# A change to a kernel

A Trainium2 kernel in raw Bass. Each change is traced through the code before it is run; then its result is given, and at the end why.

## The inputs

From the reference program:

~~~python
kernel_name = 'mk_conv_attn_hybrid_d2_conv_nchw768_r4_b6fe8a'
~~~

The reference program's inputs, by name, type and shape:

~~~text
x: float32 [4, 192, 16, 16]
L0_conv_w1: float32 [2, 8, 24, 24]
L0_conv_b1: float32 [2, 8, 24]
L0_conv_w2: float32 [2, 8, 24, 24]
L0_conv_b2: float32 [2, 8, 24]
L1_attn_w_qkv: float32 [192, 576]
L1_attn_b_qkv: float32 [576]
L1_attn_w_proj: float32 [192, 192]
L1_attn_b_proj: float32 [192]
L1_ffn_w_gate: float32 [192, 16]
L1_ffn_expert_bias: float32 [16]
L1_ffn_wg: float32 [16, 192, 384]
L1_ffn_wu: float32 [16, 192, 384]
L1_ffn_wd: float32 [16, 384, 192]
L1_ffn_swg: float32 [192, 384]
L1_ffn_swu: float32 [192, 384]
L1_ffn_swd: float32 [384, 192]
~~~

## The kernel

This version passes the check below. Parts that the changes do not touch are left out, as marked.

~~~python
from contextlib import ExitStack
import numpy as np
import concourse.bass as bass
from concourse import mybir
F32 = mybir.dt.float32
BF16 = mybir.dt.bfloat16
F16 = mybir.dt.float16
F32R = mybir.dt.float32r
I32 = mybir.dt.int32
U32 = mybir.dt.uint32
ALU = mybir.AluOpType
ACT = mybir.ActivationFunctionType
AX = mybir.AxisListType
B, C, H, W = 4, 192, 16, 16
N = H * W
TOK = B * N
NT = TOK // 128
CH = C // 2
WF = W // 2 + 1
MODES = H * WF
MA = 80
MB = MODES - MA
BLK = 24
GC = 2 * BLK
GROUPS = C // GC
IM = 64
LAMBDA = 0.01
HEADS, HD = 12, 16
HPT = HEADS // 2
SCALE = HD ** -0.5
E, TOPK, FF = 16, 2, 384
FC = FF // 128
TILE = 128
TILES = (TOK * TOPK + E * (TILE - 1)) // TILE
SLOTS = TILES * TILE
GU = 2 * 2 * FF
DN = FC * C
EXTRA = 11300
LATE = 14
EPS = 1e-5
HALVES = (range(0, NT // 2), range(NT // 2, NT))
NORM_PARTS = (range(0, NT - 2), range(NT - 2, NT))
WQ = 4 * 128 + C
BIAS_SET = 5
MEMBER_STEP = 5 + 2 * NT + 3
def constants():
# ... lines 47 to 59 left out
    f = np.concatenate([
        forward.reshape(2, 128, 2 * MODES).transpose(1, 0, 2).reshape(128, -1),
        np.eye(128),
        np.tile(np.arange(128), (128, 1)),
# ... lines 64 to 66 left out
        np.tile(128 * np.arange(32), (128, 1)),
    ], 1).astype(np.float32)
    before = (p[:, None] < p[None, :]) * 1.0
# ... lines 70 to 72 left out
F_FWD = 0
F_IDENT = F_FWD + 2 * 2 * MODES
F_IOTA = F_IDENT + 128
F_INV = F_IOTA + 128
F_TOKEN = F_INV + 3 * N
F_MASK = F_TOKEN + NT * TOPK
F_TILE0 = F_MASK + HPT
F_ALL = F_TILE0 + 32
def program(nc, a, out):
    ctx = ExitStack()
    with ctx:
        def sb(name, shape, dt=F32):
            return ctx.enter_context(nc.sbuf_tensor(name, shape, dt))
        def sem(name):
            return ctx.enter_context(nc.semaphore(name))
        xhat_rows = nc.dram_tensor("xhat_rows", [TOK, C], F32).ap()
        slot_rows = nc.dram_tensor("slot_rows", [SLOTS, C], F32).ap()
# ... lines 90 to 98 left out
        before, ones, upto = cb[:, 0:128], cb[:, 128:256], cb[0:E, 256:256 + E]
        down_all = sb("down_all", [128, E * DN])
        shared_gu = sb("shared_gu", [128, GU])
# ... lines 102 to 104 left out
        with nc.sbuf_tensor("rounded", [128, E * GU + EXTRA], F32R) as rounded:
            pass
        main = sb("main", [128, E * GU + EXTRA])
        at = [(E - LATE) * GU]
        def carve(cols, start=None):
            at[0] = (at[0] if start is None else start) + cols
            assert at[0] <= E * GU + EXTRA, at[0]
            return main[:, at[0] - cols:at[0]]
        def carve_r(cols):
            carve(cols)
            return rounded[:, at[0] - cols:at[0]]
# ... lines 116 to 143 left out
        xhat = probs_flat[:, 0:NT * C].rearrange("p (t c) -> p t c", t=NT)
        recip = carve(2 * N).rearrange("p (s n) -> p s n", s=2)
        den = recip
        stats = carve(NT * 6).rearrange("p (t s) -> p t s", t=NT)
        meanvar = carve(NT * 2).rearrange("p (t s) -> p t s", t=NT)
        std = carve(NT)
        rstd = carve(NT)
        eps_col = sb("eps_col", [128, 1])[:, :]
        warm = sb("warm", [128, 1])[:, :]
        wqkv_raw = carve(2 * WQ).rearrange("p (k n) -> p k n", k=2)
        wqkv = [carve_r(2 * WQ).rearrange("p (k n) -> p k n", k=2) for _ in range(2)]
        wproj = carve(3 * C).rearrange("p (j n) -> p j n", j=3)
        bproj = carve(C)
        x2T = carve(B * 2 * N, E * GU).rearrange("p (b k n) -> p b k n", b=B, k=2)
        xhat2 = carve(NT * C).rearrange("p (t c) -> p t c", t=NT)
        assert at[0] <= after_xT
        carve(0, after_xT)
        hid_s = carve(FC * 512).rearrange("p (f n) -> p f n", f=FC)
        silu_s = [carve(512) for _ in range(2)]
        weight = carve(NT * TOPK).rearrange("p (t k) -> p t k", t=NT)
        slot_i = carve(NT * TOPK).bitcast(I32)
        slot_token = carve(32).bitcast(U32)
        expert_i = carve(32).bitcast(I32)
        temporary = at[0]
        logit = carve(NT * E).rearrange("p (t e) -> p t e", t=NT)
        prob = carve(NT * E).rearrange("p (t e) -> p t e", t=NT)
        small = carve(NT * 4).rearrange("p (s t) -> p s t", s=4)
        top = carve(NT * 8).rearrange("p (t k) -> p t k", t=NT)
        top_i = carve(NT * 8).bitcast(U32).rearrange("p (t k) -> p t k", t=NT)
        top_f = carve(NT * TOPK).rearrange("p (t k) -> p t k", t=NT)
        chosen = carve(NT * TOPK * E).rearrange("p (t k e) -> p t k e", t=NT, k=TOPK)
        member = carve(NT * E // 2).bitcast(BF16).rearrange("p (t e) -> p t e", t=NT)
        at_slot = carve(NT * TOPK * E).rearrange("p (t k e) -> p t k e", t=NT, k=TOPK)
# ... lines 177 to 199 left out
        bank = [ctx.enter_context(nc.psum_tensor(f"bank{i}", [128, 512], F32)) for i in range(8)]
        names = """ld_fwd ld_const ld_w1 ld_w2 ld_res ld_attn ld_qkv ld_shared ld_experts ld_late
        zeroed w_zeroed w_split bias_zeroed eps_set negated
        spec_done spec_act spec_dve hid_done hid_ready y_done y_clipped y_ready img_done img_ready
        tok_done tok_ready tok_b_ready stats_ready mv_ready std_ready rstd_ready xhat_ready
        xT_done xT_high xT_low qk_done v_done q_high q_low k_high k_low k_masked_pool k_masked_dve v_ready smax_done smax_ready rT_done qmax_ready
        st_done exp_ready pv_done recip_ready den_ready norm_ready proj_done attn_ready
        stats2 mv2 std2 rstd2 xhat2_ready xhat2_stored x2T_done x2T_ready
        logits_done exp_logit_ready route rank_done count_done base_done end_done inv_done
        padded_ready ended_ready onehot_ready expert_ready slot_token_ready
        sg_done su_done silu_s_ready hid_s_ready shared_done shared_ready
        xg_done xgT_ready gate_done up_done silu_ready hidden_ready hT_done hT_ready down_done y_out_ready
        mixed half_mixed outT_done outT_ready stored""".split()
        S = {n: sem(n) for n in names}
        ld_pix = [sem(f"ld_pix{b}") for b in range(B)]
        gathered = [sem(f"gathered{p}") for p in range(2)]
        y_stored = [sem(f"y_stored{p}") for p in range(2)]
        back = [sem(f"back{i}") for i in range(NT)]
        block = ctx.enter_context(nc.Block())
        def one_head_keys(engine, b, part, t):
            return engine.tensor_tensor(k_sb[part][:, b % 2, t], k_all[part][:, t, :].bitcast(F32).unsqueeze(1).broadcast_to([128, HPT, N]),
                                        mask.unsqueeze(2).broadcast_to([128, HPT, N]), ALU.mult)
        def shared_banks(u):
            return ((0, 2), (1, 3), (6, 7))[u % FC]
        def max_bank(n):
            return bank[2 + n % 3 if n < 12 else n % 2][:, :]
        def max_units(b, u):
            upto = lambda v: max(0, min(12, -(-12 * (v - 3) // 7)))
            return range(upto(u), upto(u + 1)) if b + 1 < B else range(0)
        def spectrum_units():
            for pair in range(2):
                for b in range(2 * pair, 2 * pair + 2):
                    yield bank[(3 * pair + b % 2) % 4][0:MA, 0:2 * C], y_low[0:MA, b].rearrange("p q r c -> p (q r c)")
                yield bank[(3 * pair + 2) % 4][:, 0:2 * C], y_high[:, 2 * pair:2 * pair + 2, :].rearrange("p b c -> p (b c)")
        def load_pixels(queue, b):
            queue.dma_start(pix[:, b, 0:2 * C].rearrange("p (k c) -> p k c", k=2),
                            a["x"][b].rearrange("c h w -> (c h w)").rearrange("(k p c) -> p k c", k=2, p=128)).then_inc(ld_pix[b], 16)
        def load_blocks(queue, dst, src, sem):
            for k in range(2):
                i, o = slice(BLK * k, BLK * k + BLK), slice(BLK * k, BLK * k + BLK)
                im = slice(IM + BLK * k, IM + BLK * k + BLK)
                block_k = src.rearrange("r (q k) i o -> k r i q o", k=2)[k]
                for r in range(2):
                    queue.dma_start(dst[i, :, r, o], block_k[r]).then_inc(sem, 16)
                    queue.dma_start(dst[im, :, 1 - r, o], block_k[r]).then_inc(sem, 16)
        @block.sync
        def _(sp):
# ... lines 247 to 254 left out
            sp.dma_start(x_res, a["x"].rearrange("b c h w -> (b c h w)")
                         .rearrange("(q p f) -> p q f", q=2, p=128)).then_inc(S["ld_res"], 16)
            sp.wait_ge(S["w_zeroed"], 4)
            for m in range(2):
                for k in range(2):
# ... lines 260 to 272 left out
            sp.dma_start(sg[:, :, 0:FF], a["swg"].rearrange("(k p) f -> p k f", k=2)).then_inc(S["ld_shared"], 16)
            sp.dma_start(sg[:, :, FF:], a["swu"].rearrange("(k p) f -> p k f", k=2)).then_inc(S["ld_shared"], 16)
            sp.dma_start(shared_dn[:, :].rearrange("p (k c) -> p k c", k=FC),
                         a["swd"].rearrange("(k p) c -> p k c", k=FC)).then_inc(S["ld_shared"], 16)
            for e in range(E - LATE):
                sp.dma_start(gu_e(e)[:, :, 0:FF], a["wg"][e].rearrange("(k p) f -> p k f", k=2)).then_inc(S["ld_experts"], 16)
                sp.dma_start(gu_e(e)[:, :, FF:], a["wu"][e].rearrange("(k p) f -> p k f", k=2)).then_inc(S["ld_experts"], 16)
            for e in range(E):
                sp.dma_start(dn_e(e), a["wd"][e].rearrange("(k p) c -> p k c", k=FC)).then_inc(S["ld_experts"], 16)
            first = E - LATE
            keys = [first + 2 + 4 * part + 2 * slot + e for slot in range(2) for part in range(2) for e in range(2)]
            for wait, count, experts in (("st_done", 12 * (B - 1), keys[:4]), ("st_done", 12 * B, keys[4:] + [first, first + 1]),
                                         ("pv_done", 3 * B, range(first + 10, E))):
                sp.wait_ge(S[wait], count)
                for e in experts:
                    sp.dma_start(gu_e(e)[:, :, 0:FF], a["wg"][e].rearrange("(k p) f -> p k f", k=2)).then_inc(S["ld_late"], 16)
                    sp.dma_start(gu_e(e)[:, :, FF:], a["wu"][e].rearrange("(k p) f -> p k f", k=2)).then_inc(S["ld_late"], 16)
            def store(t, p):
                sp.wait_ge(S["y_out_ready"], t + 1)
                sp.dma_start(slot_rows[bass.ds(t * TILE, TILE), :], y_out[:, p, :]).then_inc(y_stored[p], 16)
            with sp.Fori(0, TILES // 2) as i:
                store(2 * i, 0)
                store(2 * i + 1, 1)
            store(TILES - 1, 0)
            for b in range(B):
                sp.wait_ge(S["outT_ready"], b + 1)
                sp.dma_start(out[b].rearrange("(k p) h w -> p k (h w)", k=2), out_T[0:CH, b]).then_inc(S["stored"], 16)
            sp.wait_ge(S["stored"], 16 * B)
        @block.gpsimd
        def _(pool):
            nc.gpsimd.memset(w1, 0.0).then_inc(S["zeroed"], 1)
            nc.gpsimd.memset(b1, 0.0).then_inc(S["zeroed"], 1)
            nc.gpsimd.memset(w2, 0.0).then_inc(S["zeroed"], 1)
            nc.gpsimd.memset(pix[:, :, 2 * C:], 0.0).then_inc(S["zeroed"], 1)
            pool.wait_ge(S["zeroed"], 4)
            nc.gpsimd.memset(b1[32:IM, :], 1.0).then_inc(S["zeroed"], 1)
            pool.wait_ge(S["zeroed"], 5)
            nc.gpsimd.memset(wqkv_raw, 0.0).then_inc(S["w_zeroed"], 1)
            nc.gpsimd.memset(wproj, 0.0).then_inc(S["w_zeroed"], 1)
            nc.gpsimd.memset(wgate[:, :, :], 0.0).then_inc(S["w_zeroed"], 1)
            pool.wait_ge(S["w_zeroed"], 3)
            nc.gpsimd.memset(wqkv_raw[CH:CH + 1, 1, 256:512].rearrange("p (t n) -> p t n", t=2)[:, :, CH:CH + HPT], 1.0).then_inc(S["w_zeroed"], 1)
            pool.wait_ge(S["w_zeroed"], 4)
            nc.gpsimd.memset(shared_gu[CH:, :], 0.0).then_inc(S["w_zeroed"], 1)
            pool.wait_ge(S["w_zeroed"], 5)
            for i, (part, value) in enumerate(((xT[0][CH:, :, :, :], 0.0), (xT[0][CH:CH + 1, :, 1, :], 1.0), (xT[1][CH:, :, :, :], 0.0),
                                               (v_sb, 1.0), (negmax, 0.0))):
                nc.gpsimd.memset(part.bitcast(F32), value).then_inc(S["bias_zeroed"], 1)
                pool.wait_ge(S["bias_zeroed"], i + 1)
            pool.wait_ge(S["tok_ready"], B)
            pool.wait_ge(S["ld_attn"], 8 * 16)
            nc.gpsimd.tensor_tensor(tok_b[:, :, :], tok[:, :, :],
                                    bproj[:, :].unsqueeze(1).broadcast_to([128, NT, C]), ALU.add).then_inc(S["tok_b_ready"], 1)
            for b in range(B):
                if b >= 2:
                    pool.wait_ge(S["st_done"], 12 * (b - 1))
                for part, t in ((0, 0), (1, 0), (1, 1)):
                    pool.wait_ge(S["k_high"] if part == 0 else S["k_low"], b + 1)
                    one_head_keys(nc.gpsimd, b, part, t).then_inc(S["k_masked_pool"], 1)
            pool.wait_ge(S["v_done"], B)
            pool.wait_ge(S["k_masked_pool"], 3 * B)
            nc.gpsimd.memset(x2T[CH:, :, :, :], 0.0).then_inc(S["bias_zeroed"], 1)
            pool.wait_ge(S["bias_zeroed"], BIAS_SET + 1)
            nc.gpsimd.memset(x2T[CH:CH + 1, :, 1, :], 1.0).then_inc(S["bias_zeroed"], 1)
            for t in range(NT):
                pool.wait_ge(S["xhat2_ready"], t + 1)
                pool.dma_start(xhat_rows[128 * t:128 * t + 128, :], xhat2[:, t, :]).then_inc(S["xhat2_stored"], 16)
            pool.wait_ge(S["xhat2_stored"], 16 * NT)
            pool.wait_ge(S["slot_token_ready"], 1)
            for t in range(TILES):
                if t >= 2:
                    pool.wait_ge(S["xg_done"], t - 1)
                pool.indirect_dma_start(xg[:, t % 2, :], None, xhat_rows,
                                        bass.IndirectOffsetOnAxis(ap=slot_token[:, t:t + 1], axis=0)).then_inc(gathered[t % 2], 16)
            pool.wait_ge(y_stored[0], 16 * ((TILES + 1) // 2))
            pool.wait_ge(y_stored[1], 16 * (TILES // 2))
            for t in range(NT):
                for k in range(TOPK):
                    j = t * TOPK + k
                    pool.indirect_dma_start(y_back[:, t, k, :], None, slot_rows,
                                            bass.IndirectOffsetOnAxis(ap=slot_i[:, j:j + 1].bitcast(U32), axis=0)).then_inc(back[t], 16)
        @block.scalar
        def _(act):
            for b in (0, 2):
# ... lines 357 to 362 left out
            for b in range(B):
                act.wait_ge(S["spec_done"], 2 * b + 1)
                act.activation(spec[:, 0:2, b * MODES:(b + 1) * MODES],
                               bank[2 * b % 4][:, 0:2 * MODES].rearrange("p (q m) -> p q m", q=2), ACT.Copy).then_inc(S["spec_act"], 1)
            act.wait_ge(S["ld_w1"], 10 * 16)
            for v in range(2 * GROUPS):
# ... lines 369 to 374 left out
            def token_major(s):
                pair, h = s // 2, s % 2
                act.wait_ge(S["tok_done"], s + 1)
                dst = tok[:, 4 * pair + h:4 * pair + h + 3:2, :].rearrange("p b (g i) -> p b g i", i=3)
                src = bank[s][:, 0:3 * 128].rearrange("p (i b g) -> p b g i", i=3, b=2)
                act.activation(dst, src, ACT.Copy).then_inc(S["tok_ready"], 1)
            def deviations(tiles, mv, std_sem):
                act.wait_ge(S[mv], tiles.stop)
                act.activation(std[:, tiles.start:tiles.stop], meanvar[:, tiles.start:tiles.stop, 1], ACT.Sqrt, bias=eps_col).then_inc(S[std_sem], 1)
            def xT_high(b):
                act.wait_ge(S["xT_done"], b + 1)
                act.activation(xT[0][0:CH, b, :, :], bank[4 + b][0:CH, :].rearrange("p (k n) -> p k n", k=2), ACT.Copy).then_inc(S["xT_high"], 1)
            def high_parts(b):
                act.wait_ge(S["qk_done"], b + 1)
                if b >= 1:
                    act.wait_ge(S["k_masked_pool"], 3 * b)
                    act.wait_ge(S["k_masked_dve"], b)
                act.activation(k_all[0], bank[1][:, :].rearrange("p (t n) -> p t n", t=2), ACT.Copy).then_inc(S["k_high"], 1)
                if b >= 2:
                    act.wait_ge(S["st_done"], 12 * (b - 1))
                act.activation(q_sb[0][:, b % 2], bank[0][:, :].rearrange("p (t n) -> p t n", t=2), ACT.Copy).then_inc(S["q_high"], 1)
            def values(b):
                if b == 0:
                    act.wait_ge(S["bias_zeroed"], BIAS_SET)
                act.wait_ge(S["v_done"], b + 1)
                if b >= 2:
                    act.wait_ge(S["pv_done"], 3 * (b - 1))
                act.activation(v_sb[:, b % 2, :, :, 0:HD],
                               bank[5][:, 0:2 * C].rearrange("p (k h d) -> p k h d", k=2, d=HD), ACT.Copy).then_inc(S["v_ready"], 1)
            def tokens_for_experts(b):
                act.wait_ge(S["x2T_done"], b + 1)
                act.activation(x2T[0:CH, b, :, :], bank[b % 2][0:CH, :].rearrange("p (k n) -> p k n", k=2), ACT.Copy).then_inc(S["x2T_ready"], 1)
            def shared_silu(u):
                act.wait_ge(S["sg_done"], u + 1)
                if u >= 2:
                    act.wait_ge(S["hid_s_ready"], u - 1)
                act.activation(silu_s[u % 2], bank[shared_banks(u)[0]][:, :], ACT.Silu).then_inc(S["silu_s_ready"], 1)
# ... lines 412 to 449 left out
            def columns(t, p):
                act.wait_ge(S["xg_done"], t + 1)
                if not (isinstance(t, int) and t < 2):
                    act.wait_ge(S["up_done"], t - 1)
                act.activation(xgT[0:CH, p, :, :], bank[5][0:CH, 0:256].rearrange("p (k n) -> p k n", k=2), ACT.Copy).then_inc(S["xgT_ready"], 1)
            def gate(t, p):
                act.wait_ge(S["gate_done"], t + 1)
                if not (isinstance(t, int) and t < 2):
                    act.wait_ge(S["hidden_ready"], t - 1)
                act.activation(silu[:, p, :], bank[p][:, 0:FF], ACT.Silu).then_inc(S["silu_ready"], 1)
            def hidden_columns(t):
                act.wait_ge(S["hT_done"], t + 1)
                if not (isinstance(t, int) and t < 1):
                    act.wait_ge(S["down_done"], t)
                act.activation(hiddenT, bank[4][:, 0:FF], ACT.Copy).then_inc(S["hT_ready"], 1)
            def step(t, p):
                if not (isinstance(t, int) and t + 1 >= TILES):
                    gate(t + 1, 1 - p)
                hidden_columns(t)
                if not (isinstance(t, int) and t + 2 >= TILES):
                    columns(t + 2, p)
            columns(0, 0)
            gate(0, 0)
            columns(1, 1)
            step(0, 0)
            step(1, 1)
            with act.Fori(1, (TILES - 3) // 2) as i:
                step(2 * i, 0)
                step(2 * i + 1, 1)
            for t in range(TILES - 3, TILES):
                step(t, t % 2)
            for u in range(FC, 2 * FC):
                shared_silu(u)
            for b in range(B):
                act.wait_ge(S["outT_done"], b + 1)
                act.activation(out_T[0:CH, b, :, :], bank[b][0:CH, :].rearrange("p (k n) -> p k n", k=2), ACT.Copy).then_inc(S["outT_ready"], 1)
        @block.vector
        def _(dve):
            vec = nc.vector
            vec.memset(eps_col, EPS).then_inc(S["eps_set"], 1)
            for b in range(B):
                dve.wait_ge(S["spec_done"], 2 * b + 2)
                vec.tensor_copy(spec[:, 2:4, b * MODES:(b + 1) * MODES],
                                bank[(2 * b + 1) % 4][:, 0:2 * MODES].rearrange("p (q m) -> p q m", q=2)).then_inc(S["spec_dve"], 1)
                if b == 1:
                    for w, loaded, count in ((w1, "ld_w1", 10), (w2, "ld_w2", 9)):
                        dve.wait_ge(S[loaded], 16 * count)
                        vec.tensor_scalar(w[IM:, :, 0, :], w[IM:, :, 0, :], -1.0, None, ALU.mult).then_inc(S["negated"], 1)
            dve.wait_ge(S["ld_qkv"], 8 * 16)
            for cols, scale in ((slice(0, 256), SCALE), (slice(256, WQ), 1.0)):
                vec.tensor_scalar(wqkv[0][:, :, cols], wqkv_raw[:, :, cols], scale, None, ALU.mult).then_inc(S["w_split"], 1)
            dve.wait_ge(S["w_split"], 2)
            for cols, scale in ((slice(0, 256), SCALE), (slice(256, WQ), 1.0)):
                vec.scalar_tensor_tensor(wqkv[1][:, :, cols], wqkv_raw[:, :, cols], scale, wqkv[0][:, :, cols].bitcast(F32),
                                         ALU.mult, ALU.subtract).then_inc(S["w_split"], 1)
            for u, (v, dst) in enumerate(spectrum_units()):
                dve.wait_ge(S["y_done"], u + 1)
                c = clipped[0:v.shape[0], u % 2]
                vec.tensor_scalar(c, v, LAMBDA, -LAMBDA, ALU.min, ALU.max).then_inc(S["y_clipped"], 1)
                dve.wait_ge(S["y_clipped"], u + 1)
                vec.tensor_tensor(dst, v, c, ALU.subtract).then_inc(S["y_ready"], 1)
            dve.wait_ge(S["ld_res"], 16)
            def add_input(z):
                pair, jj = z // 2, z % 2
                dve.wait_ge(S["img_done"], z + 1)
                vec.tensor_tensor(img[:, pair, 384 * jj:384 * jj + 384], bank[4 + z][:, 0:384],
                                  x_res[:, pair, 384 * jj:384 * jj + 384], ALU.add).then_inc(S["img_ready"], 1)
            def statistics(tiles, sem_stats, sem_mv, ready):
                for t in tiles:
                    ready(t)
                    vec.bn_stats(stats[:, t, :], tok[:, t, :]).then_inc(S[sem_stats], 1)
                for t in tiles:
                    dve.wait_ge(S[sem_stats], t + 1)
                    vec.bn_aggr(meanvar[:, t, :], stats[:, t, :]).then_inc(S[sem_mv], 1)
            def normal(tiles, dst, part, sem_std, sem_rstd, sem_out):
                dve.wait_ge(S[sem_std], part + 1)
                vec.reciprocal(rstd[:, tiles.start:tiles.stop], std[:, tiles.start:tiles.stop]).then_inc(S[sem_rstd], 1)
                dve.wait_ge(S[sem_rstd], part + 1)
                for t in tiles:
                    vec.tensor_scalar(dst[:, t, :], tok[:, t, :], meanvar[:, t, 0:1], rstd[:, t:t + 1],
                                      ALU.subtract, ALU.mult).then_inc(S[sem_out], 1)
            def xT_low(b):
                dve.wait_ge(S["xT_high"], b + 1)
                vec.tensor_tensor(xT[1][0:CH, b, :, :], bank[4 + b][0:CH, :].rearrange("p (k n) -> p k n", k=2),
                                  xT[0][0:CH, b, :, :].bitcast(F32), ALU.subtract).then_inc(S["xT_low"], 1)
            def low_parts(b):
                dve.wait_ge(S["k_high"], b + 1)
                if b >= 1:
                    dve.wait_ge(S["k_masked_pool"], 3 * b)
                vec.tensor_tensor(k_all[1], bank[1][:, :].rearrange("p (t n) -> p t n", t=2), k_all[0].bitcast(F32), ALU.subtract).then_inc(S["k_low"], 1)
                if b >= 2:
                    dve.wait_ge(S["st_done"], 12 * (b - 1))
                one_head_keys(vec, b, 0, 1).then_inc(S["k_masked_dve"], 1)
                dve.wait_ge(S["q_high"], b + 1)
                vec.tensor_tensor(q_sb[1][:, b % 2], bank[0][:, :].rearrange("p (t n) -> p t n", t=2), q_sb[0][:, b % 2].bitcast(F32),
                                  ALU.subtract).then_inc(S["q_low"], 1)
            def maxima(b, units):
                for u in units:
                    n, qh, g6 = 12 * b + u, u // 6, u % 6
                    if b >= 1 and u == 0:
                        dve.wait_ge(S["rT_done"], b)
                    dve.wait_ge(S["smax_done"], n + 1)
                    col = CH + 2 * g6 % HPT
                    vec.tensor_reduce(negmax[:, g6 // 3, qh, col:col + 2], max_bank(n).rearrange("p (h n) -> p h n", h=2),
                                      AX.X, ALU.max, negate=True).then_inc(S["smax_ready"], 1)
            def maxima_to_queries(b):
                dve.wait_ge(S["rT_done"], b + 1)
                dve.wait_ge(S["q_high"], b + 1)
                vec.tensor_copy(q_sb[0][CH:CH + HPT, b % 2], bank[5][CH:CH + HPT, :].rearrange("p (t n) -> p t n", t=2)).then_inc(S["qmax_ready"], 1)
            def normalise(quad):
                b, j, s = quad // 3, quad % 3, quad % 2
                dve.wait_ge(S["pv_done"], quad + 1)
                vec.reciprocal(recip[:, s], bank[6 + s][:, 0:N]).then_inc(S["recip_ready"], 1)
                dve.wait_ge(S["recip_ready"], quad + 1)
                vec.stream_shuffle(den[:, s], recip[:, s], [HD + i % HD for i in range(32)]).then_inc(S["den_ready"], 1)
                dve.wait_ge(S["den_ready"], quad + 1)
                if b >= 2 and j == 0:
                    dve.wait_ge(S["proj_done"], b - 1)
                vec.tensor_tensor(o_sb[:, b % 2, j], bank[6 + s][:, 0:N], den[:, s], ALU.mult).then_inc(S["norm_ready"], 1)
            def add_attention(b):
                dve.wait_ge(S["proj_done"], b + 1)
                if b == 0:
                    dve.wait_ge(S["tok_b_ready"], 1)
                vec.tensor_tensor(tok[:, 2 * b:2 * b + 2, :], tok_b[:, 2 * b:2 * b + 2, :],
                                  bank[5][:, 0:2 * C].rearrange("p (h c) -> p h c", h=2), ALU.add).then_inc(S["attn_ready"], 1)
# ... lines 575 to 607 left out
            def shared_hidden(u):
                dve.wait_ge(S["silu_s_ready"], u + 1)
                dve.wait_ge(S["su_done"], u + 1)
                if u == FC:
                    dve.wait_ge(S["shared_done"], 2)
                vec.tensor_tensor(hid_s[:, u % FC, :], silu_s[u % 2], bank[shared_banks(u)[1]][:, :], ALU.mult).then_inc(S["hid_s_ready"], 1)
            def shared_rows(u):
                dve.wait_ge(S["shared_done"], u + 1)
                vec.tensor_tensor(tok_b[:, 2 * u:2 * u + 2, :], tok[:, 2 * u:2 * u + 2, :],
                                  bank[7 - u % 2][:, 0:2 * C].rearrange("p (h c) -> p h c", h=2), ALU.add).then_inc(S["shared_ready"], 1)
            steps = [0]
            def step(instruction):
                steps[0] += 1
                instruction.then_inc(S["route"], 1)
                dve.wait_ge(S["route"], steps[0])
            def per_tile(x, n=E):
                return x.unsqueeze(2).broadcast_to([128, NT, n])
            def put(instruction):
                steps[0] += 1
                instruction.then_inc(S["route"], 1)
# ... lines 628 to 651 left out
            step(vec.tensor_scalar(padded_i[0:E, :], count_i[0:E, :], -TILE, None, ALU.bitwise_and))
            vec.tensor_copy(padded[0:E, :], padded_i[0:E, :]).then_inc(S["padded_ready"], 1)
            shared_hidden(0)
            dve.wait_ge(S["base_done"], 1)
# ... lines 656 to 663 left out
            dve.wait_ge(S["end_done"], 1)
            vec.tensor_tensor(ended[0:E, :], bank[4][0:E, 384:416], tile_start, ALU.is_le).then_inc(S["ended_ready"], 1)
            pairs = NT * TOPK
            put(vec.tensor_tensor(is_part, iota.unsqueeze(1).broadcast_to([128, pairs, 128]),
                                  part_f.unsqueeze(2).broadcast_to([128, pairs, 128]), ALU.is_equal))
            step(vec.tensor_tensor(is_tile, iota[:, 0:32].unsqueeze(1).broadcast_to([128, pairs, 32]),
                                   tile_f.unsqueeze(2).broadcast_to([128, pairs, 32]), ALU.is_equal))
            vec.tensor_tensor(id_tile, is_tile, token_id.unsqueeze(2).broadcast_to([128, pairs, 32]), ALU.mult).then_inc(S["onehot_ready"], 1)
            shared_hidden(1)
            dve.wait_ge(S["inv_done"], 1)
            vec.tensor_copy(slot_token, bank[5][:, 128:160]).then_inc(S["slot_token_ready"], 1)
            vec.tensor_scalar(expert_i[0:1, :], bank[4][0:1, 448:480], float(E - 1), None, ALU.min).then_inc(S["expert_ready"], 1)
            shared_hidden(2)
            def hidden_rows(t, p):
                dve.wait_ge(S["silu_ready"], t + 1)
                dve.wait_ge(S["up_done"], t + 1)
                if not (isinstance(t, int) and t < 2):
                    dve.wait_ge(S["hT_done"], t - 1)
                vec.tensor_tensor(hidden[:, p, :], silu[:, p, :], bank[2 + p][:, 0:FF], ALU.mult).then_inc(S["hidden_ready"], 1)
            def down_rows(t, p, half):
                dve.wait_ge(S["down_done"], t + 1)
                if not (isinstance(t, int) and t < 2):
                    dve.wait_ge(y_stored[p], 16 * half)
                vec.tensor_copy(y_out[:, p, :], bank[6][:, 0:C]).then_inc(S["y_out_ready"], 1)
            def expert_step(t, p, half):
                if not (isinstance(t, int) and t + 1 >= TILES):
                    hidden_rows(t + 1, 1 - p)
                down_rows(t, p, half)
            shared_rows(0)
            shared_rows(1)
            hidden_rows(0, 0)
            expert_step(0, 0, 0)
            expert_step(1, 1, 0)
            with dve.Fori(1, (TILES - 3) // 2) as i:
                expert_step(2 * i, 0, i)
                expert_step(2 * i + 1, 1, i)
            for t in range(TILES - 3, TILES):
                expert_step(t, t % 2, t // 2)
            def mix(t):
                dve.wait_ge(back[t], 16 * TOPK)
                vec.scalar_tensor_tensor(tok[:, t, :], y_back[:, t, 0, :], weight[:, t, 0:1], tok_b[:, t, :], ALU.mult, ALU.add).then_inc(S["half_mixed"], 1)
                dve.wait_ge(S["half_mixed"], t + 1)
                vec.scalar_tensor_tensor(tok_b[:, t, :], y_back[:, t, 1, :], weight[:, t, 1:2], tok[:, t, :], ALU.mult, ALU.add).then_inc(S["mixed"], 1)
            for u in range(FC, 2 * FC):
                shared_hidden(u)
            dve.wait_ge(S["shared_ready"], 2)
            for t in range(NT // 2):
# ... lines 711 to 717 left out
        def _(pe):
# ... lines 719 to 721 left out
            for u in range(2 * B):
# ... lines 723 to 725 left out
                if u >= 4:
                    pe.wait_ge(S["spec_dve" if u % 2 else "spec_act"], (u - 4) // 2 + 1)
                for q in range(2):
                    for k in range(2):
# ... lines 730 to 735 left out
            for v in range(2 * GROUPS):
# ... lines 737 to 741 left out
                mm(bank[4 + v % 4][:, 0:2 * MODES], w1[:, q, :, :], spec[:, q, bp * 2 * MODES:(bp + 1) * 2 * MODES],
                   start=True, stop=True).then_inc(S["hid_done"], 1)
            pe.wait_ge(S["negated"], 2)
            pe.wait_ge(S["spec_act"], B)
# ... lines 746 to 776 left out
            def token_major(s):
                pair, h = s // 2, s % 2
                pe.wait_ge(S["img_ready"], 2 * (pair + 1))
                if s == 0:
                    pe.wait_ge(S["y_ready"], 6)
                for i in range(3):
                    last = tr(bank[s][:, 128 * i:128 * i + 128], img[:, pair, 256 * i + 128 * h:256 * i + 128 * h + 128], ident)
                last.then_inc(S["tok_done"], 1)
            def xhat_T(b):
                if b == 2:
                    pe.wait_ge(S["img_ready"], 4)
                pe.wait_ge(S["xhat_ready"], 2 * b + 2)
                for k in range(2):
                    for h in range(2):
                        last = tr(bank[4 + b][0:CH, 256 * k + 128 * h:256 * k + 128 * h + 128], xhat[:, 2 * b + h, k * CH:(k + 1) * CH], ident)
                last.then_inc(S["xT_done"], 1)
            def mm3(dst, w, x, first=True, last=True):
                mm(dst, w(0), x(0), start=first, stop=False)
                mm(dst, w(0), x(1), start=False, stop=False)
                return mm(dst, w(1), x(0), start=False, stop=last)
# ... lines 797 to 812 left out
            def project_v(b):
                if b == 0:
                    pe.wait_ge(S["xT_low"], 2)
                elif b == 1:
                    pe.wait_ge(S["v_ready"], 1)
                else:
                    pe.wait_ge(S["qmax_ready"], b)
                for h in range(2):
                    for k in range(2):
                        last = mm3(bank[5][:, h * C:(h + 1) * C], lambda i: xT[i][:, b, k, 128 * h:128 * h + 128],
                                   lambda i: wqkv[i][:, k, 512:WQ], k == 0, k == 1)
                last.then_inc(S["v_done"], 1)
# ... lines 825 to 840 left out
            def maxima_rows(b):
                pe.wait_ge(S["smax_ready"], 12 * b + 12)
                if b == 0:
                    pe.wait_ge(S["v_ready"], 2)
                elif b == 1:
                    pe.wait_ge(S["qmax_ready"], 1)
                else:
                    pe.wait_ge(S["attn_ready"], b - 1)
                for t in range(2):
                    for qh in range(2):
                        last = tr(bank[5][0:CH + HPT, t * N + 128 * qh:t * N + 128 * qh + 128], negmax[:, t, qh, :], ident)
                last.then_inc(S["rT_done"], 1)
# ... lines 853 to 866 left out
            def attend(quad):
                b, j, s = quad // 3, quad % 3, quad % 2
                pe.wait_ge(S["exp_ready"], 4 * quad + 4)
                if quad >= 2:
                    pe.wait_ge(S["norm_ready"], quad - 1)
                for kh in range(2):
                    for h in range(4):
                        last = mm(bank[6 + s][32 * h:32 * h + 32, 0:N], v_sb[:, b % 2, kh, 4 * j + h, :], probs[:, s, kh, h, :],
                                  start=(kh == 0), stop=(kh == 1))
                last.then_inc(S["pv_done"], 1)
# ... lines 877 to 922 left out
            def shared_gate_up(u):
                half, f = u // FC, u % FC
                for m in range(2):
                    for b in range(2):
                        for k in range(2):
                            last = mm(bank[shared_banks(u)[m]][:, b * N:(b + 1) * N],
                                      shared_gu[:, k * 2 * FF + m * FF + 128 * f:k * 2 * FF + m * FF + 128 * f + 128],
                                      x2T[:, 2 * half + b, k, :], start=(k == 0), stop=(k == 1))
                    last.then_inc(S["su_done" if m else "sg_done"], 1)
            def shared_down(u):
                for h in range(2):
                    t = 2 * u + h
                    for f in range(FC):
                        last = mm(bank[7 - u % 2][:, h * C:(h + 1) * C], hid_s[:, f, 128 * (t % 4):128 * (t % 4) + 128],
                                  shared_dn[:, f * C:(f + 1) * C], start=(f == 0), stop=(f == FC - 1))
                last.then_inc(S["shared_done"], 1)
            def rank_and_count():
                pe.wait_ge(S["route"], MEMBER_STEP)
                rank = bank[5][:, 0:NT * E].rearrange("p (t e) -> p t e", t=NT)
                for t in range(NT):
                    last = mm(bank[4][0:E, 256:384], member[:, t, :], ones, start=(t == 0), stop=(t == NT - 1))
                last.then_inc(S["count_done"], 1)
                mm(rank, before, member, start=True, stop=False, skip_group_check=True)
                for t in range(NT - 1):
                    mm(rank[:, t + 1:, :], ones, member[:, t:t + 1, :].broadcast_to([128, NT - 1 - t, E]),
                       start=False, stop=False, skip_group_check=True)
            def base():
                pe.wait_ge(S["padded_ready"], 1)
                rank = bank[5][:, 0:NT * E].rearrange("p (t e) -> p t e", t=NT)
                mm(rank, padded[0:E, :], before[0:E, 0:E].unsqueeze(1).broadcast_to([E, NT, E]), start=False, stop=True,
                   skip_group_check=True).then_inc(S["base_done"], 1)
                mm(bank[4][0:E, 384:416], upto, padded[0:E, 0:32], start=True, stop=True).then_inc(S["end_done"], 1)
            def slot_tokens():
                pe.wait_ge(S["ended_ready"], 1)
                mm(bank[4][0:1, 448:480], ones[0:E, 0:1], ended[0:E, :], start=True, stop=True)
                pe.wait_ge(S["onehot_ready"], 1)
                for s in range(NT * TOPK):
                    last = mm(bank[5][:, 128:160], is_part[:, s, :], id_tile[:, s, :], start=(s == 0), stop=(s == NT * TOPK - 1))
                last.then_inc(S["inv_done"], 1)
            def tokens_for_experts(b):
                pe.wait_ge(S["xhat2_ready"], 2 * b + 2)
                if b >= 2:
                    pe.wait_ge(S["x2T_ready"], b - 1)
                for k in range(2):
                    for h in range(2):
                        last = tr(bank[b % 2][0:CH, 256 * k + 128 * h:256 * k + 128 * h + 128], xhat2[:, 2 * b + h, k * CH:(k + 1) * CH], ident)
                last.then_inc(S["x2T_done"], 1)
            def gate_logits(tiles):
                for t in tiles:
                    for k in range(2):
                        last = mm(bank[4][:, t * E:(t + 1) * E], x2T[:, t // 2, k, 128 * (t % 2):128 * (t % 2) + 128],
                                  wgate[:, k, :], start=(k == 0), stop=(k == 1))
                last.then_inc(S["logits_done"], 1)
# ... lines 976 to 1001 left out
            pe.wait_ge(S["ld_late"], 16 * 2 * LATE)
            pe.wait_ge(S["expert_ready"], 1)
            pe.wait_ge(S["slot_token_ready"], 1)
            def tokens_T(t, p, half):
                pe.wait_ge(gathered[p], 16 * half + 16)
                if not (isinstance(t, int) and t < 1):
                    pe.wait_ge(S["xgT_ready"], t)
                for k in range(2):
                    last = tr(bank[5][0:CH, 128 * k:128 * k + 128], xg[:, p, k * CH:(k + 1) * CH], ident)
                last.then_inc(S["xg_done"], 1)
            def gate_up(t, p, m, e):
                if m == 0:
                    pe.wait_ge(S["xgT_ready"], t + 1)
                if not (isinstance(t, int) and t < 2):
                    pe.wait_ge(S["hidden_ready" if m else "silu_ready"], t - 1)
                for k in range(2):
                    last = mm(bank[2 * m + p][:, 0:FF], xgT[0:CH, p, k, :], main[0:CH, bass.ds(e * GU + k * 2 * FF + m * FF, FF)],
                              start=(k == 0), stop=(k == 1))
                last.then_inc(S["up_done" if m else "gate_done"], 1)
            def hidden_T(t, p):
                pe.wait_ge(S["hidden_ready"], t + 1)
                if not (isinstance(t, int) and t < 1):
                    pe.wait_ge(S["hT_ready"], t)
                for f in range(FC):
                    last = tr(bank[4][:, 128 * f:128 * f + 128], hidden[:, p, 128 * f:128 * f + 128], ident)
                last.then_inc(S["hT_done"], 1)
            def down(t, e):
                pe.wait_ge(S["hT_ready"], t + 1)
                if isinstance(t, int) and t < 1:
                    pe.wait_ge(S["shared_ready"], 2)
                else:
                    pe.wait_ge(S["y_out_ready"], t)
                for f in range(FC):
                    last = mm(bank[6][:, 0:C], hiddenT[:, 128 * f:128 * f + 128], down_all[:, bass.ds(e * DN + f * C, C)],
                              start=(f == 0), stop=(f == FC - 1))
                last.then_inc(S["down_done"], 1)
            def expert(t):
                return pe.value_load(expert_i[0:1, bass.ds(t, 1)], min_val=0, max_val=E - 1)
            def step(t, p, half):
                more = not (isinstance(t, int) and t + 1 >= TILES)
                if more:
                    e = expert(t + 1)
                    gate_up(t + 1, 1 - p, 0, e)
                hidden_T(t, p)
                if more:
                    gate_up(t + 1, 1 - p, 1, e)
                if not (isinstance(t, int) and t + 2 >= TILES):
                    tokens_T(t + 2, p, half + 1)
                down(t, expert(t))
            tokens_T(0, 0, 0)
            e0 = expert(0)
            gate_up(0, 0, 0, e0)
            gate_up(0, 0, 1, e0)
            tokens_T(1, 1, 0)
            step(0, 0, 0)
            step(1, 1, 0)
            with pe.Fori(1, (TILES - 3) // 2) as i:
                step(2 * i, 0, i)
                step(2 * i + 1, 1, i)
            for t in range(TILES - 3, TILES):
                step(t, t % 2, t // 2)
            pe.wait_ge(S["silu_ready"], TILES)
            pe.wait_ge(S["hidden_ready"], TILES)
            pe.wait_ge(S["y_out_ready"], TILES)
            for u in range(FC, 2 * FC):
                shared_gate_up(u)
            pe.wait_ge(S["hid_s_ready"], 2 * FC)
            shared_down(2)
            shared_down(3)
            for b in range(B):
                pe.wait_ge(S["mixed"], 2 * b + 2)
                for k in range(2):
                    for h in range(2):
                        last = tr(bank[b][0:CH, 256 * k + 128 * h:256 * k + 128 * h + 128], tok_b[:, 2 * b + h, k * CH:(k + 1) * CH], ident)
                last.then_inc(S["outT_done"], 1)
_NAMES = {"x": "x", "w1": "L0_conv_w1", "b1": "L0_conv_b1", "w2": "L0_conv_w2", "b2": "L0_conv_b2",
# ... lines 1078 to 1080 left out
def kernel(**inputs):
    import concourse.bacc as bacc
    from concourse.bass_utils import run_bass_kernel_spmd
    nc = bacc.Bacc("TRN2", target_bir_lowering=False, num_devices=1)
    tables = constants()
    arrays = {k: np.ascontiguousarray(inputs[v]) for k, v in _NAMES.items()}
    arrays.update(tables_f32=tables[0], tables_bf16=tables[1])
    aps = {k: nc.dram_tensor(k, v.shape, mybir.dt.from_np(v.dtype), kind="ExternalInput").ap() for k, v in arrays.items()}
    out = nc.dram_tensor("out", [B, C, H, W], F32, kind="ExternalOutput").ap()
    program(nc, aps, out)
    return run_bass_kernel_spmd(nc, [arrays], core_ids=[0]).results[0]["out"]
~~~

## The check

Each version is built for the chip and then run in the instruction-level simulator with its race detector on. The run must end, and the outputs must be finite and agree with the reference within bounds. A version can fail by a data race, a semaphore race, a deadlock, NaN or inf, wrong values, a read of memory that it has not written, or a refusal by the build. The simulator fills memory that was never written with NaN and refuses most reads of bytes that still belong to an earlier tile.

## Change 1, to the kernel above

~~~diff
--- before.py
+++ after.py
@@ -32,6 +32,9 @@
 FC = FF // 128
 TILE = 128
 TILES = (TOK * TOPK + E * (TILE - 1)) // TILE
+SURE = TOK * TOPK // TILE
+PAIRS = (TILES - 1) // 2
+assert SURE % 2 == 0 and TILES % 2 == 1
 SLOTS = TILES * TILE
 GU = 2 * 2 * FF
 DN = FC * C
@@ -164,6 +167,8 @@
         slot_i = carve(NT * TOPK).bitcast(I32)
         slot_token = carve(32).bitcast(U32)
         expert_i = carve(32).bitcast(I32)
+        used_i = carve(2).bitcast(I32)
+        tile_used = carve(32)
         temporary = at[0]
         logit = carve(NT * E).rearrange("p (t e) -> p t e", t=NT)
         prob = carve(NT * E).rearrange("p (t e) -> p t e", t=NT)
@@ -206,7 +211,7 @@
         st_done exp_ready pv_done recip_ready den_ready norm_ready proj_done attn_ready
         stats2 mv2 std2 rstd2 xhat2_ready xhat2_stored x2T_done x2T_ready
         logits_done exp_logit_ready route rank_done count_done base_done end_done inv_done
-        padded_ready ended_ready onehot_ready expert_ready slot_token_ready
+        padded_ready ended_ready onehot_ready expert_ready used_ready slot_token_ready
         sg_done su_done silu_s_ready hid_s_ready shared_done shared_ready
         xg_done xgT_ready gate_done up_done silu_ready hidden_ready hT_done hT_ready down_done y_out_ready
         mixed half_mixed outT_done outT_ready stored""".split()
@@ -219,6 +224,24 @@
         def one_head_keys(engine, b, part, t):
             return engine.tensor_tensor(k_sb[part][:, b % 2, t], k_all[part][:, t, :].bitcast(F32).unsqueeze(1).broadcast_to([128, HPT, N]),
                                         mask.unsqueeze(2).broadcast_to([128, HPT, N]), ALU.mult)
+        def loop_pairs(engine, step, skipped=None):
+            with engine.Fori(1, SURE // 2) as i:
+                step(2 * i, 0, i)
+                step(2 * i + 1, 1, i)
+            used = engine.value_load(used_i[0:1, 0:1], min_val=SURE, max_val=TILES)
+            with engine.Fori(SURE // 2, PAIRS - 1) as i:
+                with engine.If(used > 2 * i):
+                    step(2 * i, 0, i)
+                    step(2 * i + 1, 1, i)
+                if skipped:
+                    with engine.Else():
+                        skipped(False)
+            with engine.If(used > 2 * (PAIRS - 1)):
+                for t in range(2 * (PAIRS - 1), TILES):
+                    step(t, t % 2, t // 2)
+            if skipped:
+                with engine.Else():
+                    skipped(True)
         def shared_banks(u):
             return ((0, 2), (1, 3), (6, 7))[u % FC]
         def max_bank(n):
@@ -290,10 +313,13 @@
             def store(t, p):
                 sp.wait_ge(S["y_out_ready"], t + 1)
                 sp.dma_start(slot_rows[bass.ds(t * TILE, TILE), :], y_out[:, p, :]).then_inc(y_stored[p], 16)
-            with sp.Fori(0, TILES // 2) as i:
-                store(2 * i, 0)
-                store(2 * i + 1, 1)
-            store(TILES - 1, 0)
+            def skipped(last):
+                sp.sem_inc(y_stored[0], 32 if last else 16)
+                sp.sem_inc(y_stored[1], 16)
+            store(0, 0)
+            store(1, 1)
+            sp.wait_ge(S["expert_ready"], 2)
+            loop_pairs(sp, lambda t, p, half: store(t, p), skipped)
             for b in range(B):
                 sp.wait_ge(S["outT_ready"], b + 1)
                 sp.dma_start(out[b].rearrange("(k p) h w -> p k (h w)", k=2), out_T[0:CH, b]).then_inc(S["stored"], 16)
@@ -339,11 +365,19 @@
                 pool.dma_start(xhat_rows[128 * t:128 * t + 128, :], xhat2[:, t, :]).then_inc(S["xhat2_stored"], 16)
             pool.wait_ge(S["xhat2_stored"], 16 * NT)
             pool.wait_ge(S["slot_token_ready"], 1)
-            for t in range(TILES):
+            def gather(t):
                 if t >= 2:
                     pool.wait_ge(S["xg_done"], t - 1)
                 pool.indirect_dma_start(xg[:, t % 2, :], None, xhat_rows,
                                         bass.IndirectOffsetOnAxis(ap=slot_token[:, t:t + 1], axis=0)).then_inc(gathered[t % 2], 16)
+            for t in range(SURE + 2):
+                gather(t)
+            pool.wait_ge(S["expert_ready"], 2)
+            used = pool.value_load(used_i[0:1, 0:1], min_val=SURE, max_val=TILES)
+            for t in range(SURE + 2, TILES, 2):
+                with pool.If(used > t - 2):
+                    for tt in range(t, min(t + 2, TILES)):
+                        gather(tt)
             pool.wait_ge(y_stored[0], 16 * ((TILES + 1) // 2))
             pool.wait_ge(y_stored[1], 16 * (TILES // 2))
             for t in range(NT):
@@ -473,11 +507,8 @@
             columns(1, 1)
             step(0, 0)
             step(1, 1)
-            with act.Fori(1, (TILES - 3) // 2) as i:
-                step(2 * i, 0)
-                step(2 * i + 1, 1)
-            for t in range(TILES - 3, TILES):
-                step(t, t % 2)
+            act.wait_ge(S["expert_ready"], 2)
+            loop_pairs(act, lambda t, p, half: step(t, p), lambda last: act.sem_inc(S["silu_ready"], 2))
             for u in range(FC, 2 * FC):
                 shared_silu(u)
             for b in range(B):
@@ -674,6 +705,11 @@
             vec.tensor_copy(slot_token, bank[5][:, 128:160]).then_inc(S["slot_token_ready"], 1)
             vec.tensor_scalar(expert_i[0:1, :], bank[4][0:1, 448:480], float(E - 1), None, ALU.min).then_inc(S["expert_ready"], 1)
             shared_hidden(2)
+            vec.tensor_scalar(tile_used[0:1, 0:32], bank[4][0:1, 448:480], float(E), None, ALU.is_lt).then_inc(S["used_ready"], 1)
+            dve.wait_ge(S["used_ready"], 1)
+            vec.reduce_sum(tile_used[0:1, 0:1], tile_used[0:1, 0:32], AX.X).then_inc(S["used_ready"], 1)
+            dve.wait_ge(S["used_ready"], 2)
+            vec.tensor_copy(used_i[0:1, 0:1], tile_used[0:1, 0:1]).then_inc(S["expert_ready"], 1)
             def hidden_rows(t, p):
                 dve.wait_ge(S["silu_ready"], t + 1)
                 dve.wait_ge(S["up_done"], t + 1)
@@ -694,11 +730,11 @@
             hidden_rows(0, 0)
             expert_step(0, 0, 0)
             expert_step(1, 1, 0)
-            with dve.Fori(1, (TILES - 3) // 2) as i:
-                expert_step(2 * i, 0, i)
-                expert_step(2 * i + 1, 1, i)
-            for t in range(TILES - 3, TILES):
-                expert_step(t, t % 2, t // 2)
+            def skipped(last):
+                dve.sem_inc(S["hidden_ready"], 2)
+                dve.sem_inc(S["y_out_ready"], 3 if last else 2)
+            dve.wait_ge(S["expert_ready"], 2)
+            loop_pairs(dve, expert_step, skipped)
             def mix(t):
                 dve.wait_ge(back[t], 16 * TOPK)
                 vec.scalar_tensor_tensor(tok[:, t, :], y_back[:, t, 0, :], weight[:, t, 0:1], tok_b[:, t, :], ALU.mult, ALU.add).then_inc(S["half_mixed"], 1)
@@ -1055,11 +1091,8 @@
             tokens_T(1, 1, 0)
             step(0, 0, 0)
             step(1, 1, 0)
-            with pe.Fori(1, (TILES - 3) // 2) as i:
-                step(2 * i, 0, i)
-                step(2 * i + 1, 1, i)
-            for t in range(TILES - 3, TILES):
-                step(t, t % 2, t // 2)
+            pe.wait_ge(S["expert_ready"], 2)
+            loop_pairs(pe, step)
             pe.wait_ge(S["silu_ready"], TILES)
             pe.wait_ge(S["hidden_ready"], TILES)
             pe.wait_ge(S["y_out_ready"], TILES)
~~~

### Trace

1. The hunks.
 - Constants: SURE = 2048/128 = 16. TILES = 4080//128 = 31. PAIRS = 15. Both asserts hold (16 even, 31 odd).
 - Carves: `used_i` (2 columns) and `tile_used` (32) before `temporary`. The later carves that follow on from them or start at `temporary` move up 34 columns.
 - Semaphore `used_ready`.
 - `loop_pairs`: a sure loop, a conditional loop, and a conditional tail of three tiles.
 - SP: stores 0 and 1, a wait on `expert_ready` 2, the loop, and `sem_inc` on `y_stored` when skipping.
 - Pool: gathers 0..17 unconditional, then conditional pairs.
 - ACT, DVE, PE: the old loop is replaced. ACT skips with `silu_ready` +2. DVE skips with `hidden_ready` +2 and `y_out_ready` +2 or +3. PE skips with nothing.
 - DVE: computes the used count from bank 4 into `tile_used`, then `used_i`.

2. Are all tiles covered? `Fori(1, 8)` gives tiles 2..15. `Fori(8, 14)` gives 16..27. The tail is `range(28, 31)`. With 0 and 1 peeled, the total is 31, and the order matches the old loop. In the loops t is an expression, so the integer exceptions do not fire. The largest look-ahead there is 27+2 = 29, which is in range.

3. Is the count right? Bank 4 row 0, columns 448:480, holds per tile the number of experts ended at or before the tile start. `is_lt` 16.0 gives 1 for a used tile, and the sum is the used count. At least 16 tiles are needed for 2048 pairs, and at most 31, so min_val and max_val fit. The write goes to SBUF fp32 from one PSUM input, then is converted to I32. Each of the three operations is separated by a wait: `used_ready` 1, `used_ready` 2, then `expert_ready`. The reduction writes column 0 of its own input. The single result follows the whole row, so no later element is lost.

4. Can bank 4 be rewritten before the new read? PE's next write is `hidden_T(0)`, which waits `hidden_ready` 1. That comes from `hidden_rows(0)`, issued on DVE after the `used_ready` waits. The shared-expert banks are 0-3, 6 and 7. This closes on `dve.wait_ge(S["used_ready"], 1)`.

5. Is `used_i` written before every `value_load`? SP, Pool, ACT, DVE and PE all wait `expert_ready` 2. The second increment rides on the `tensor_copy` into `used_i`, and the first is complete before it on the same engine. PE's older wait for 1 still means `expert_i` is ready. SP's new wait does not block DVE: the DVE copy needs no store to finish. Space grows by 136 bytes per partition. The carves in lines 177 to 199 are left out, so the total cannot be formed.

6. Do gathers and transposes match? Gather pair t (18, 20, ..., 30) runs if used > t-2. PE consumes it in `tokens_T(t, ...)` inside step t-2, under used > t-2. The same condition holds for 30 in step 28. The Pool wait `xg_done >= t - 1` needs `tokens_T(t-2)`. For t = 18 that is tile 16, in the unconditional step 14, and for t = 20 it is tile 18, under used > 16. No gather waits for a skipped transpose.

7. Do the final counts close? `silu_ready`: gates 0..30 make 31. A loop pair gives 2, and the tail gives gates 29 and 30, also 2, so +2 fits both. `hidden_ready` is the same. `y_out_ready`: 2 per pair and 3 in the tail. `y_stored[0]`: 16 per pair and 32 for tiles 28 and 30. `y_stored[1]`: 16 each. Pool's waits 256 and 240 and PE's three waits for 31 are met exactly, with no deadlock.

8. Is the skip path taken? Sixteen experts with about 128 pairs each, padded to 128, use near 24 tiles. With used = 24, pairs 12, 13 and the tail are skipped. Skipped slots are not addressed by `slot_i`, since real pairs lie in used tiles. Wrong values do not follow from the skipping itself.

9. Are the manual increments on `y_stored` ordered? SP skips pair 12 after issuing store(23), which waits `y_out_ready` 24 by intention. DVE's per-step waits on `y_stored` are then past, and no later step runs. Only Pool's full-sum waits remain, and these cannot pass while a real store is missing. This one closes arithmetically.

10. Is the increment on `y_out_ready` ordered after the last real copy? With used = 24, DVE ends step 23 with `vec.tensor_copy(y_out[:, p, :], bank[6][:, 0:C]).then_inc(S["y_out_ready"], 1)`, which is to bring the count from 23 to 24. The next DVE instructions are the comparison for i = 12 and then `dve.sem_inc(S["hidden_ready"], 2)` and `dve.sem_inc(S["y_out_ready"], 3 if last else 2)`. No wait stands between the copy and these. By the Trainium skill, "PSUM — Partial Sum Buffer", an increment carried by a sequencer-only instruction waits only for earlier instructions to be dispatched, and is no completion signal. The count can then go 23 → 25 with the copy in flight. SP's store(23) waits `y_out_ready` >= 24 and may be met by the manual increment instead of the copy's. It would then read `y_out[:, 1, :]` too early.

11. Does a second semaphore show the same shape? On ACT, gate(24) is issued in step(23), then `hidden_columns(23)` and `columns(25)`, then `act.sem_inc(S["silu_ready"], 2)`. DVE's `hidden_rows(24)` waits `silu_ready` >= 25, the count of gate(24). ACT has no wait on its own gate before the manual increment. The waits between, `hT_done` 24, `down_done` 23, `xg_done` 26 and `up_done` 24, come from PE work that does not depend on gate(24). They buy time but no order. So 24+2 = 26 can meet the wait for 25.

12. Might DVE's own progress order these? DVE's wait for the hidden rows precedes its skips, and ACT's skip does not depend on DVE's hidden row 24. For the `y_out` case, SP alone waits for 24; DVE does not wait for `y_out_ready` itself. No printed line closes either. Whether `sem_inc` drains its engine first is not shown.

13. Weighing: addressing, counts, gather pairing and the final sums hold. The open fault is that waits meant for the last real copy and last real gate can be met by the free-standing increments. The data hazards on `y_out` and `silu` follow from it, so the semaphore fault would be named first. It depends on `sem_inc` not being ordered after the engine's completions, which leaves a real chance of a pass. The forecast is a semaphore race.

Verdict before the run: it fails with a semaphore race (chance of passing: 42 in 100).

### Result

The version failed with a semaphore race.

~~~text
SemaphoreRace: DVE (I-1453) increments semaphore 195:y_out_ready from 26 to 28 and is not ordered after SP (I-3600)'s wait for it >= 26, which can be met by DVE (I-1450) (incremented it to 26) and also by this update: on hardware the wait may pass after either.
~~~

## Trying a fix

Steps 10 and 11 found this. DVE's I-1453 moves `y_out_ready` 26 to 28 unordered after I-1450; SP's I-3600 waits for 26. Each skip needs own-completion waits before incrementing: `y_out_ready` 2*i, `hidden_ready` and `silu_ready` 2*i + 1. Ordered `y_out_ready` also orders SP's `y_stored` increments.

~~~diff
--- before.py
+++ after.py
@@ -236,5 +236,5 @@
                 if skipped:
                     with engine.Else():
-                        skipped(False)
+                        skipped(i, False)
             with engine.If(used > 2 * (PAIRS - 1)):
                 for t in range(2 * (PAIRS - 1), TILES):
@@ -242,5 +242,5 @@
             if skipped:
                 with engine.Else():
-                    skipped(True)
+                    skipped(PAIRS - 1, True)
         def shared_banks(u):
             return ((0, 2), (1, 3), (6, 7))[u % FC]
@@ -314,5 +314,5 @@
                 sp.wait_ge(S["y_out_ready"], t + 1)
                 sp.dma_start(slot_rows[bass.ds(t * TILE, TILE), :], y_out[:, p, :]).then_inc(y_stored[p], 16)
-            def skipped(last):
+            def skipped(i, last):
                 sp.sem_inc(y_stored[0], 32 if last else 16)
                 sp.sem_inc(y_stored[1], 16)
@@ -509,5 +509,8 @@
             step(1, 1)
             act.wait_ge(S["expert_ready"], 2)
-            loop_pairs(act, lambda t, p, half: step(t, p), lambda last: act.sem_inc(S["silu_ready"], 2))
+            def skipped(i, last):
+                act.wait_ge(S["silu_ready"], 2 * i + 1)
+                act.sem_inc(S["silu_ready"], 2)
+            loop_pairs(act, lambda t, p, half: step(t, p), skipped)
             for u in range(FC, 2 * FC):
                 shared_silu(u)
@@ -731,5 +734,7 @@
             expert_step(0, 0, 0)
             expert_step(1, 1, 0)
-            def skipped(last):
+            def skipped(i, last):
+                dve.wait_ge(S["hidden_ready"], 2 * i + 1)
+                dve.wait_ge(S["y_out_ready"], 2 * i)
                 dve.sem_inc(S["hidden_ready"], 2)
                 dve.sem_inc(S["y_out_ready"], 3 if last else 2)
~~~

At skipped pair i, steps 0 to 2i-1 have issued 2i output copies and 2i+1 gates and hidden rows. The new waits ask for exactly those counts, so they cannot deadlock, and every manual increment follows the increments that PE, SP, ACT or DVE counted. The tail passes 14, giving 28 and 29. The remaining risk is a second fault on `y_stored` or in left-out aliases; a pass is likelier. Chance of passing: 80 in 100.

The patched version passed the check.

The pass bears out that the three added waits, on ACT and DVE, cure the fault together; no hunk was tested alone, and the patched version was not run on a chip. By the printed lines the wait for `y_out_ready` removes the reported race and the wait for `silu_ready` removes that of step 11. The wait for `hidden_ready` removes none: the waits on it before the skip, in `hidden_T`, `gate_up` and ACT's `gate`, are already behind DVE's wait for `down_done`, and the increment still in flight is counted only by PE's final wait for 31. They give up the overlap of a skip with its engine's last real work. "Each skip" is too wide: SP's skip got no such wait, and its increments are instead ordered after DVE's `y_stored` waits. The counts of issued work at skipped pair i hold for the first skipped pair; at a later one, the increments of the earlier skips make up part of the same counts.

## Why change 1 failed

For a wait for at least a count, an increment that it did not count is safe when ordered after the wait, or after the increments that the wait counted. The manual increment on `y_out_ready` was ordered after neither. In the earlier kernel each increment rode on the completing instruction of its own tile.

A chip would be at risk too: by the rule from the Trainium skill in step 10, SP could store `y_out` before the copy lands. Such corruption was not run.

The trace in hindsight. The forecast was right. Step 10 decided it, with the right semaphore, engine and waiter.

The example of 24 used tiles was an estimate: the run had 25 or 26, since tile 25 was copied and the pair of 26 and 27 skipped. The wait hit was therefore store(25), not store(23).

The result settles the doubt in step 12 for the checker: `sem_inc` after the copy does not close the race.

Step 11's second fault, `silu_ready` raised by hand on ACT, was not run to a message. The patched version keeps that increment but puts a wait for ACT's own gate before it. Step 8's claim that skipped slots are not addressed rested on routing lines left out. The pass agrees with it for the inputs of the check only.

To carry over. When a skipped branch makes up semaphore counts with a free-standing increment, check each wait still pending on that semaphore: if the engine's last real increment may be in flight and the count waited for can be reached without it, the made-up one can satisfy the wait.
